# A change to a kernel

A Trainium2 kernel in Tile. Each change is traced through the code before it is run; then its result is given, and at the end why.

## The inputs

From the reference program:

~~~python
kernel_name = 'mk_macaron_d2_jaxref_r8_8a33c1'
~~~

The reference program's inputs, by name, type and shape:

~~~text
L0_attn_x: float32 [4, 512, 128]
L0_attn_in_proj_w: float32 [512, 128]
L0_attn_conv_w: float32 [256, 1, 4]
L0_attn_conv_b: float32 [256]
L0_attn_x_proj_w: float32 [33, 256]
L0_attn_dt_proj_w: float32 [256, 1]
L0_attn_dt_proj_b: float32 [256]
L0_attn_A_log: float32 [256, 16]
L0_attn_D: float32 [256]
L0_attn_out_proj_w: float32 [128, 256]
L0_ffn_w1_w: float32 [512, 128]
L0_ffn_w1_s: float32 [512]
L0_ffn_w2_w: float32 [512, 128]
L0_ffn_w2_s: float32 [512]
L0_ffn_h1_w: float32 [512, 512]
L0_ffn_h1_s: float32 [512]
L0_ffn_h2_w: float32 [512, 512]
L0_ffn_h2_s: float32 [512]
L0_ffn_w3_w: float32 [128, 512]
L0_ffn_w3_s: float32 [128]
L1_attn_Wq: float32 [128, 1024]
L1_attn_bq: float32 [1024]
L1_attn_Wkv: float32 [128, 256]
L1_attn_bkv: float32 [256]
L1_attn_Wo: float32 [1024, 128]
L1_ffn_gate_w: float32 [64, 128]
L1_ffn_gate_bias: float32 [64]
L1_ffn_Wg: float32 [64, 88, 128]
L1_ffn_Wu: float32 [64, 88, 128]
L1_ffn_Wd: float32 [64, 128, 88]
L1_ffn_Sg: float32 [176, 128]
L1_ffn_Su: float32 [176, 128]
L1_ffn_Sd: float32 [128, 176]
~~~

## The kernel

This version passes the check below. Parts that the changes do not touch are left out, as marked.

~~~python
from contextlib import ExitStack
import numpy as np
import concourse.bacc as bacc
import concourse.bass as bass
import concourse.tile as tile
from concourse import mybir
from concourse._compat import with_exitstack
from concourse.bass_utils import run_bass_kernel_spmd
from concourse.masks import make_identity
F32 = mybir.dt.float32
U32 = mybir.dt.uint32
AF = mybir.ActivationFunctionType
ALU = mybir.AluOpType
AX = mybir.AxisListType
PSUM = bass.MemoryType.PSUM
P = 128
NB, S, D = 4, 512, 128
NT = S // P
HID = 512
NH = HID // P
DI, NST, DCONV = 256, 16, 4
NC = DI // P
HEADS = 8
E, I, SI = 64, 88, 176
NG, EG, TOPG = 8, 8, 4
NF = E * I // P
# ... lines 27 to 35 stand in the diff
V_S1, V_S2, V_H1, V_H2, V_S3 = 0, 4, 8, 12, 16
V_CW, V_CB, V_DTB, V_DD, V_AL = 17, 25, 27, 29, 31
V_BQ, V_BK, NV = 63, 71, 72
@with_exitstack
def macaron(ctx: ExitStack, tc: tile.TileContext, a: dict, out: bass.AP):
    nc = tc.nc
    const = ctx.enter_context(tc.tile_pool(name="const", bufs=1))
    first_layer = ExitStack()
# ... lines 44 to 49 stand in the diff
        t = ps_aux.tile([P, S], F32, tag="aux", name="aux")
        return t[:parts]
    def acc(tag):
        return ps_acc.tile([P, S], F32, tag=tag, name=tag)
    def load(name, shape, pool=const, parts=1):
        t = pool.tile(shape, F32, tag=name, name=name)
        n = shape[1] // parts
        for i in range(parts):
            nc.sync.dma_start(out=t[:, i * n : (i + 1) * n], in_=a[name][:, i * n : (i + 1) * n])
        return t
    xs = []
# ... lines 61 to 72 left out
    xp_w = load("xp_w", [P, NC, 1 + 2 * NST], layer1)
    dt_w = load("dt_w", [1, DI], layer1)
    neg_a = layer1.tile([P, NR, NC, NQ], F32, tag="neg_a", name="neg_a")
    for m in range(NM):
        for c in range(NC):
            lo = V_AL + c * NST + m * NQ
            nc.sync.dma_start(
                out=neg_a[m * R : (m + 1) * R, :, c, :],
# ... lines 81 to 86 stand in the diff
    nc.gpsimd.memset(mean_w, 1.0 / D)
    eps = const.tile([P, 1], F32, tag="eps", name="eps")
    nc.gpsimd.memset(eps, EPS)
    ident = const.tile([P, P], F32, tag="ident", name="ident")
    make_identity(nc, ident)
    sum4 = layer1.tile([P, R], F32, tag="sum4", name="sum4")
    skip = layer1.tile([P, NC, P], F32, tag="skip", name="skip")
    half_s3 = layer1.tile([P, 1], F32, tag="half_s3", name="half_s3")
# ... lines 95 to 101 left out
    def col(i):
        return vec[:, i : i + 1]
# ... lines 104 to 112 left out
    def wait_for(first, then):
        tc.add_manual_dep(
            then.ins,
            first.ins.name,
            mybir.DependencyInfo(mybir.DependencyClass.Sync, mybir.DependencyReason.DATA),
            reason="order",
        )
# ... lines 120 to 126 left out
    def layernorm(b, out_pool=None):
        mu = aux()
        nc.tensor.matmul(mu, lhsT=mean_w, rhs=xs[b], start=True, stop=True)
        xm = ln.tile([P, S], F32, tag="xm", name="xm")
        nc.vector.tensor_tensor(xm, xs[b], mu, ALU.subtract)
        sq = ln.tile([P, S], F32, tag="sq", name="sq")
        nc.scalar.activation(sq, xm, AF.Square)
        var = aux()
        last = nc.tensor.matmul(var, lhsT=mean_w, rhs=sq, start=True, stop=True)
        rs = ln.tile([P, S], F32, tag="sq", name="rs")
# ... lines 137 to 143 stand in the diff
        ready = before_(0)
        for b in range(NB):
            now = ready
            if b + 1 < NB:
                ready = before_(b + 1)
            body(b, now)
    def early():
        return tc.high_priority(offset=EARLY)
    def ffn(pool, pair, b):
        def product(ps, i, w, h, c, n):
            cut = slice((2 * c + i) * P, (2 * c + i + 1) * P)
# ... lines 155 to 158 left out
                    rhs=h if n == 1 else h[:, k, :],
                    start=k == 0,
                    stop=k == n - 1,
                )
            return m
        def two():
            return pair.tile([P, 2, S], F32, tag="pair", name="pair")
# ... lines 166 to 184 stand in the diff
            nxt = pool.tile([P, NH, S], F32, tag="h", name="hn")
            both = [two(), two()]
            for c in range(NH // 2):
                product(both[c], 0, w, h, c, NH)
                yield
                last = product(both[c], 1, w, h, c, NH)
                if c:
                    with early():
                        for f in range(NH):
# ... lines 194 to 196 left out
                            if not f:
                                wait_for(last, act)
                yield
            h = nxt
        ps = two()[:, 0, :]
# ... lines 202 to 206 left out
    def mamba_first(pool, b, made):
        with early():
            xn = layernorm(b)
        yield
        xi = pool.tile([P, NC, S + DCONV - 1], F32, tag="inner", name="xi", bufs=1)
        nc.gpsimd.memset(xi[:, :, 0 : DCONV - 1], 0.0)
        with early():
            for c in range(NC):
                ps = aux()
                nc.tensor.matmul(ps, lhsT=in_w[:, c * P : (c + 1) * P], rhs=xn, start=True, stop=True)
                nc.scalar.copy(xi[:, c, DCONV - 1 :], ps)
        yield
        z = pool.tile([P, NC, S], F32, tag="z", name="z")
        xc = pool.tile([P, NC, S], F32, tag="xc", name="xc")
        cv = pool.tile([P, NC, S], F32, tag="wide", name="cv", bufs=1)
        with early():
            for c in range(NC):
                nc.vector.tensor_scalar_mul(cv[:, c, :], xi[:, c, 0:S], col(V_CW + c * DCONV))
                for k in range(1, DCONV):
                    nc.vector.scalar_tensor_tensor(
                        cv[:, c, :], xi[:, c, k : k + S], col(V_CW + c * DCONV + k), cv[:, c, :], ALU.mult, ALU.add
                    )
                nc.scalar.activation(xc[:, c, :], cv[:, c, :], AF.Silu, bias=col(V_CB + c))
            for c in range(NC):
                ps = aux()
                nc.tensor.matmul(ps, lhsT=in_w[:, DI + c * P : DI + (c + 1) * P], rhs=xn, start=True, stop=True)
                nc.scalar.activation(z[:, c, :], ps, AF.Silu)
        yield
        rows = pool.tile([1 + 2 * NST, S], F32, tag="rows", name="rows", bufs=1)
        ps = aux(1 + 2 * NST)
        with early():
            for k in range(NC):
                nc.tensor.matmul(ps, lhsT=xp_w[:, k, :], rhs=xc[:, k, :], start=k == 0, stop=k == NC - 1)
            nc.scalar.copy(rows, ps)
        kept = dram.tile([2 * NST, S], F32, tag="kept", name="kept")
        nc.sync.dma_start(out=kept, in_=rows[1:])
        yield
        both = pool.tile([P, NC, 2, S], F32, tag="both", name="both", bufs=1)
        e = pool.tile([P, NC, S + DCONV - 1], F32, tag="inner", name="e", bufs=1)[:, :, 0:S]
        with early():
            for c in range(NC):
                ps = aux()
                last = nc.tensor.matmul(
                    ps, lhsT=dt_w[:, c * P : (c + 1) * P], rhs=rows[0:1], start=True, stop=True
                )
                nc.scalar.activation(e[:, c, :], ps, AF.Abs, bias=col(V_DTB + c))
                nc.scalar.activation(both[:, c, 0, :], ps, AF.Relu, bias=col(V_DTB + c))
        yield
        u = pool.tile([P, NC, S], F32, tag="wide", name="u", bufs=1)
        spread = dram.tile([NC, P, 2, S], F32, tag="spread", name="spread")
        with early():
            table = ln_exp(last)
            for cs in (slice(0, 1), slice(1, 2)) if b == 0 else (slice(0, 2),):
                dt, dx = both[:, cs, 0, :], both[:, cs, 1, :]
                first = nc.scalar.activation(e[:, cs, :], e[:, cs, :], AF.Exp, scale=-1.0)
                after(table, first)
                nc.scalar.activation(dx, e[:, cs, :], AF.Ln, bias=1.0)
                nc.vector.tensor_scalar(u[:, cs, :], e[:, cs, :], 1.0, 1.0, ALU.add, ALU.subtract)
                nc.vector.tensor_sub(u[:, cs, :], e[:, cs, :], u[:, cs, :])
                nc.vector.tensor_add(u[:, cs, :], u[:, cs, :], dx)
                nc.vector.tensor_add(dt, dt, u[:, cs, :])
                nc.vector.tensor_mul(dx, dt, xc[:, cs, :])
                for c in range(cs.start, cs.stop):
                    nc.sync.dma_start(out=spread[c], in_=both[:, c])
        made[b] = z, xc, kept, spread, {}, {}
        yield
    def states(pool, b, made, pair):
        kept, _, bcs, _ = made[b][2:]
        t = pool.tile([P, 2, 2, S], F32, tag="bc", name="bc", bufs=3)
        by_m = kept.rearrange("(i m p q) t -> m p i (q t)", i=2, m=NM, p=2)
        for m in range(NM):
            nc.sync.dma_start(
                out=t[m * R : (m + 1) * R].rearrange("p i q t -> p i (q t)"),
                in_=by_m[m, pair].unsqueeze(0).to_broadcast([R, 2, 2 * S]),
            )
        bcs[2 * pair], bcs[2 * pair + 1] = t[:, :, 0, :], t[:, :, 1, :]
    def channels(pool, b, made, c, pair):
        _, spread, _, reps = made[b][2:]
# ... lines 285 to 290 left out
        reps[c, pair] = t
    def mamba_rest(pool, b, made):
        z, xc, _, _, bcs, reps = made[b]
        for c in range(NC):
            ys = acc("ys")
            nc.tensor.matmul(ys, lhsT=skip[:, c, :], rhs=xc[:, c, :], start=True, stop=False, skip_group_check=True)
            for pair in range(KP):
# ... lines 298 to 304 stand in the diff
                                    nc.scalar.activation(
                                        das[:, j, i, :], t[:, i, 0, :], AF.Exp,
                                        scale=neg_a[:, 2 * pair + i, c, q + j : q + j + 1],
                                    )
                    da, bc = das[:, q % 2], bcs[q]
                    h = pool.tile([P, 2, S], F32, tag="hs", name="hs", bufs=4)
                    nc.vector.tensor_mul(h, t[:, :, 1, :], bc[:, 0].unsqueeze(1).to_broadcast([P, 2, S]))
                    for i in range(2):
                        nc.vector.tensor_tensor_scan(h[:, i, :], da[:, i, :], h[:, i, :], 0.0, ALU.mult, ALU.add)
                    nc.vector.tensor_mul(h, h, bc[:, 1].unsqueeze(1).to_broadcast([P, 2, S]))
                    with early():
                        for i in range(2):
                            at = (2 * pair + i) * R
                            nc.tensor.matmul(
                                ys[at : at + R, :], lhsT=sum4, rhs=h[:, i, :], start=False,
                                stop=pair == KP - 1 and q == NQ - 1, skip_group_check=True,
                            )
                    if pair == KP - 1 and q == NQ - 1:
                        with early():
                            nc.vector.tensor_mul(z[:, c, :], z[:, c, :], ys)
                    yield
        ps = aux()
        with early():
            for k in range(NC):
# ... lines 329 to 358 stand in the diff
            for b in range(NB):
                rest = mamba_rest(pool, b, made)
                more = b + 1 < NB
                nxt = mamba_first(pool, b + 1, made) if more else iter(())
                for step in range(4 * NQ):
                    group, q = divmod(step, NQ)
                    if q == 0:
                        if group < 3:
                            channels(pool, b, made, *divmod(group + 1, KP))
                        elif more:
                            channels(pool, b + 1, made, 0, 0)
                            states(pool, b + 1, made, 0)
                    elif group == 3 and q == 2 and more:
                        states(pool, b + 1, made, 1)
# ... lines 373 to 647 stand in the diff
            for t, name in ((wg, "wg"), (wu, "wu"), (wd, "wd")):
                nc.sync.dma_start(out=t[:, cut], in_=a[name][:, cut])
        sg_w = load("sg_w", [P, SI], experts)
        su_w = load("su_w", [P, SI], experts)
        sd_w = load("sd_w", [I, 2, D], experts)
        wq = load("wq", [P, HEADS * D], experts)
        wkv = load("wkv", [P, 2 * D], experts)
        wo = load("wo", [P, HEADS, D], experts)
        pe = load("pe", [P, S], experts)
        mask = experts.tile([P, S], F32, tag="mask", name="mask")
        nc.gpsimd.memset(mask, 0.0)
# ... lines 659 to 671 stand in the diff
    ang = pos * freq[None, :].astype(np.float32)
    pe = np.zeros((S, D), np.float32)
    pe[:, 0::2] = np.sin(ang)
    pe[:, 1::2] = np.cos(ang)
    return pe.T
def _layout(x):
    def cols(v):
# ... lines 679 to 694 left out
    made = {
        "xT": x[m + "x"].reshape(-1, D).T,
        "vec": np.concatenate(vec, axis=1),
        "w1": x[f + "w1_w"].T,
        "w2": x[f + "w2_w"].T,
        "h1": rows(x[f + "h1_w"].T),
# ... lines 701 to 720 left out
        "before": np.tile((i[None, :NG] < i[:NG, None]).astype(np.float32).reshape(1, -1), (P, 1)),
# ... lines 722 to 732 left out
~~~

## The check

Each version is built for the chip and then run in the instruction-level simulator with its race detector on. The run must end, and the outputs must be finite and agree with the reference within bounds. A version can fail by a data race, a semaphore race, a deadlock, NaN or inf, wrong values, a read of memory that it has not written, or a refusal by the build. The simulator fills memory that was never written with NaN and refuses most reads of bytes that still belong to an earlier tile. Tile gives a tile its slot at its first write; tiles of one tag take their slots in the order in which the code first writes them, while other ready work may be reordered; a deadlock over slots is found when the kernel is built. The race detector takes semaphore waits and drains, with what follows from them, as order. Queue order serves between TensorE's matmuls and transposes, except in the row-tile case below; on another engine it does not order a compute instruction's write after an earlier compute instruction's read, whatever the distance. It also counts as data races, when nothing orders them, two engines on one PSUM bank and 32-partition quadrant, reads included; two matmuls from different row tiles of one tiling mode into one bank and quadrant; and two Pool instructions in which different Q7 cores both read or both write the same 16 partitions, the cores being counted from each operand's start partition. A wait on an engine's compute instruction covers its earlier compute instructions. Most reads of SBUF or PSUM bytes last written under another tensor's name are refused, padding included.

## Change 1, to the kernel above

~~~diff
--- before.py
+++ after.py
@@ -27,9 +27,11 @@
 NQ, NM, R = 4, 4, 32
 NR = P // R
 KP = NR // 2
+CHUNKS = NF + SI // I
+RING = 2
 EARLY = 3000
-FFN_STEPS = 12
-FILL = ((2, 1) * 7 + (1, 1), *[(0, 1, 1, 1) * 4] * 3)
+FFN_STEPS, ROUTE_STEPS, A_STEPS = 12, 15, 2 + NT + 4 * (HEADS + 1) + 1
+FFN_COST, MOE_COST, ROUTE_COST, STEP_COST = 4, 3, 0.3, (4.5, 4.7, 6.5, 6.5)
 EPS = 1e-5
 MASKED = -1e30
 LOWEST = -3.0e38
@@ -44,6 +46,8 @@
     layer1 = first_layer.enter_context(tc.tile_pool(name="layer1", bufs=1, side="right"))
     ln = ctx.enter_context(tc.tile_pool(name="ln", bufs=2))
     dram = ctx.enter_context(tc.tile_pool(name="dram", bufs=2, space=bass.MemoryType.DRAM))
+    pair = ctx.enter_context(tc.tile_pool(name="pair", bufs=2, space=PSUM))
+    mpool = ctx.enter_context(tc.tile_pool(name="moe", bufs=2))
     ps_acc = ctx.enter_context(tc.tile_pool(name="ps_acc", bufs=1, space=PSUM))
     ps_aux = ctx.enter_context(tc.tile_pool(name="ps_aux", bufs=2, space=PSUM))
     def aux(parts=P):
@@ -81,6 +85,10 @@
                 in_=a["vec"][:, lo : lo + NQ].rearrange("(k r) q -> r k q", k=NR),
             )
     out_w = load("out_w", [P, NC, D], layer1)
+    gate_w = load("gate_w", [P, E])
+    before = load("before", [P, NG * NG])
+    gate_b = const.tile([P, E], F32, tag="gate_b", name="gate_b")
+    nc.sync.dma_start(out=gate_b, in_=a["gate_b"].partition_broadcast(P))
     for b in range(2, NB):
         nc.sync.dma_start(out=xs[b], in_=a["xT"][:, b * S : (b + 1) * S])
     mean_w = const.tile([P, P], F32, tag="mean_w", name="mean_w")
@@ -137,7 +145,7 @@
         table = ln_exp(last)
         after(table, nc.scalar.activation(rs, var, AF.Ln, bias=eps))
         nc.scalar.activation(rs, rs, AF.Exp, scale=-0.5)
-        xn = (out_pool or ln).tile([P, S], F32, tag="xn", name="xn", bufs=3 if out_pool else 2)
+        xn = (out_pool or ln).tile([P, S], F32, tag="xn", name="xn", bufs=2)
         nc.vector.tensor_mul(xn, xm, rs)
         return xn
     def staged(before_, body):
@@ -166,19 +174,18 @@
         with early():
             xn = layernorm(b)
         yield
-        h = pool.tile([P, NH, S], F32, tag="h", name="h")
+        h = pool.tile([P, NH, S], F32, tag="h", name="h", bufs=2)
         for c in range(NH // 2):
             p1, p2 = two(), two()
             for ps, w in ((p1, w1), (p2, w2)):
                 for i in range(2):
                     product(ps, i, w, xn, c, 1)
-            g = pool.tile([P, 2, S], F32, tag="g", name="g", bufs=1)
             with early():
                 for i in range(2):
                     f = 2 * c + i
-                    nc.scalar.activation(g[:, i, :], p1[:, i, :], AF.Silu, scale=col(V_S1 + f))
+                    nc.scalar.activation(h[:, f, :], p1[:, i, :], AF.Silu, scale=col(V_S1 + f))
                     nc.vector.scalar_tensor_tensor(
-                        h[:, f, :], p2[:, i, :], col(V_S2 + f), g[:, i, :], ALU.mult, ALU.mult
+                        h[:, f, :], p2[:, i, :], col(V_S2 + f), h[:, f, :], ALU.mult, ALU.mult
                     )
             yield
         for w, v in ((h1, V_H1), (h2, V_H2)):
@@ -298,7 +305,7 @@
                 t = reps.pop((c, pair))
                 for q in range(NQ):
                     if q % 2 == 0:
-                        das = pool.tile([P, 2, 2, S], F32, tag="da", name="da", bufs=3)
+                        das = pool.tile([P, 2, 2, S], F32, tag="da", name="da", bufs=2)
                         with early():
                             for j in range(2):
                                 for i in range(2):
@@ -329,30 +336,298 @@
                 nc.tensor.matmul(ps, lhsT=out_w[:, k, :], rhs=z[:, k, :], start=k == 0, stop=k == NC - 1)
             nc.vector.tensor_add(xs[b], xs[b], ps)
         yield
-    def first_half(fpool, pair):
-        made = {}
+    def rt(shape, name):
+        return mpool.tile(shape, F32, tag=name, name=name, bufs=1)
+    def route(b):
+        xn = layernorm(b, mpool)
+        yield
+        ps = aux()[:, 0 : NT * E]
+        for t in range(NT):
+            nc.tensor.matmul(
+                ps[:, t * E : (t + 1) * E], lhsT=xn[:, t * P : (t + 1) * P], rhs=gate_w, start=True, stop=True
+            )
+        sc = rt([P, NT, E], "sc")
+        nc.scalar.activation(sc.rearrange("p t e -> p (t e)"), ps, AF.Sigmoid)
+        ch = rt([P, NT, E], "ch")
+        nc.vector.tensor_add(ch, sc, gate_b.unsqueeze(1).to_broadcast([P, NT, E]))
+        yield
+        q = NT * NG
+        g = ch.rearrange("p t (g e) -> p (t g) e", e=EG)
+        w = EG // 2
+        hi, lo = rt([P, q, w], "hi4"), rt([P, q, w], "lo4")
+        nc.vector.tensor_tensor(hi, g[:, :, 0:w], g[:, :, w:], ALU.max)
+        nc.vector.tensor_tensor(lo, g[:, :, 0:w], g[:, :, w:], ALU.min)
+        while w > 1:
+            w //= 2
+            mx, mn, ml = rt([P, q, w], f"hi{w}"), rt([P, q, w], f"mn{w}"), rt([P, q, w], f"lo{w}")
+            nc.vector.tensor_tensor(mx, hi[:, :, 0:w], hi[:, :, w:], ALU.max)
+            nc.vector.tensor_tensor(mn, hi[:, :, 0:w], hi[:, :, w:], ALU.min)
+            nc.vector.tensor_tensor(ml, lo[:, :, 0:w], lo[:, :, w:], ALU.max)
+            nc.vector.tensor_tensor(ml, ml, mn, ALU.max)
+            hi, lo = mx, ml
+            yield
+        gs = rt([P, NT, NG], "gs")
+        nc.vector.tensor_add(gs.rearrange("p t g -> p (t g)"), hi[:, :, 0], lo[:, :, 0])
+        full = [P, NT, NG, NG]
+        other, own = gs.unsqueeze(2).to_broadcast(full), gs.unsqueeze(3).to_broadcast(full)
+        gt, eq = rt(full, "gt"), rt(full, "eq")
+        nc.vector.tensor_tensor(gt, other, own, ALU.is_gt)
+        nc.vector.tensor_tensor(eq, other, own, ALU.is_equal)
+        yield
+        earlier = before.rearrange("p (i j) -> p i j", j=NG).unsqueeze(1).to_broadcast(full)
+        nc.vector.tensor_tensor(eq, eq, earlier, ALU.mult)
+        nc.vector.tensor_tensor(gt, gt, eq, ALU.add)
+        yield
+        rank = rt([P, NT, NG], "rank")
+        nc.vector.tensor_reduce(rank, gt, AX.X, ALU.add)
+        gm = rt([P, NT, NG], "gm")
+        nc.vector.tensor_single_scalar(gm, rank, float(TOPG), ALU.is_lt)
+        mk = rt([P, NT, E], "mk")
+        nc.gpsimd.memset(mk, 0.0)
+        nc.vector.copy_predicated(
+            mk.rearrange("p t (g e) -> p t g e", e=EG),
+            gm.bitcast(U32).unsqueeze(3).to_broadcast([P, NT, NG, EG]),
+            ch.rearrange("p t (g e) -> p t g e", e=EG),
+        )
+        yield
+        top = rt([P, NT, 8], "top")
+        rest = rt([P, NT, E], "rest")
+        for t in range(NT):
+            nc.vector.max(top[:, t, :], mk[:, t, :])
+            nc.vector.match_replace(rest[:, t, :], top[:, t, :], mk[:, t, :], LOWEST)
+            yield
+        w8 = rest
+        nc.vector.tensor_tensor(w8, rest, mk, ALU.not_equal)
+        nc.vector.tensor_mul(w8, w8, sc)
+        tot = rt([P, NT], "tot")
+        yield
+        nc.vector.tensor_reduce(tot, w8, AX.X, ALU.add)
+        nc.vector.tensor_scalar_add(tot, tot, 1e-20)
+        inv = rt([P, NT], "inv")
+        nc.vector.reciprocal(inv, tot)
+        nc.vector.tensor_scalar_mul(inv, inv, 2.5)
+        two = rt([P, NT, E, 2], "two")
+        nc.vector.tensor_tensor(
+            two,
+            w8.unsqueeze(3).to_broadcast([P, NT, E, 2]),
+            inv.unsqueeze(2).unsqueeze(3).to_broadcast([P, NT, E, 2]),
+            ALU.mult,
+        )
+        yield
+        pt = aux()
+        for t in range(NT):
+            nc.tensor.transpose(
+                pt[:, t * P : (t + 1) * P], two[:, t].rearrange("p e j -> p (e j)"), ident
+            )
+        rw = mpool.tile([P, S], F32, tag="rw", name="rw", bufs=2)
+        nc.scalar.copy(rw, pt)
+        routed[b] = xn, rw
+        yield
+    def moe(b, store, jobs):
+        xn, rw = routed.pop(b)
+        po = acc("po")
+        late = []
+        def down(n, w, h):
+            nc.tensor.matmul(po, lhsT=w, rhs=h, start=n == 0, stop=n == CHUNKS - 1)
+        for n in range(CHUNKS):
+            wg_, wu_, wd_, m, by_route = jobs(n)
+            pgu = pair.tile([P, 2, S], F32, tag="pair", name="pair")[:m]
+            pg, pu = pgu[:, 0, :], pgu[:, 1, :]
+            nc.tensor.matmul(pg, lhsT=wg_, rhs=xn, start=True, stop=True)
+            nc.tensor.matmul(pu, lhsT=wu_, rhs=xn, start=True, stop=True)
+            g = mpool.tile([P, S], F32, tag="g", name="g", bufs=4)[:m]
+            nc.scalar.activation(g, pg, AF.Silu)
+            if by_route:
+                nc.vector.tensor_mul(g, g, rw)
+            nc.vector.tensor_mul(g, g, pu)
+            late.append((n, wd_, g))
+            if len(late) > 1:
+                down(*late.pop(0))
+            yield
+        down(*late.pop(0))
+        nc.vector.scalar_tensor_tensor(xs[b], po, 0.5, xs[b], ALU.mult, ALU.add)
+        if store:
+            nc.sync.dma_start(out=out[:, b * S : (b + 1) * S], in_=xs[b])
+        yield
+    def attention(pool, b):
+        scale = 1.0 / float(np.sqrt(D))
+        xn = layernorm(b, pool)
+        yield
+        kt = pool.tile([P, S], F32, tag="kt", name="kt")
+        ps = aux()
+        nc.tensor.matmul(ps, lhsT=wkv[:, 0:D], rhs=xn, start=True, stop=True)
+        nc.vector.scalar_tensor_tensor(kt, ps, col(V_BK), pe, ALU.add, ALU.add)
+        vt = pool.tile([P, S], F32, tag="vt", name="vt", bufs=1)
+        ps = aux()
+        nc.tensor.matmul(ps, lhsT=wkv[:, D:], rhs=xn, start=True, stop=True)
+        nc.vector.tensor_scalar_add(vt, ps, bv)
+        yield
+        vo = pool.tile([P, NT, HEADS, D], F32, tag="vo", name="vo", bufs=1)
+        half = HEADS // 2
+        for j in range(NT):
+            for i in range(2):
+                hs = slice(i * half, (i + 1) * half)
+                ps = aux()
+                nc.tensor.matmul(ps, lhsT=vt[:, j * P : (j + 1) * P], rhs=wo[:, hs, :], start=True, stop=True)
+                nc.scalar.copy(vo[:, j, hs, :], ps)
+            yield
+        po = acc("ys")
+        def query(h):
+            ps = aux()
+            nc.tensor.matmul(ps, lhsT=wq[:, h * D : (h + 1) * D], rhs=xn, start=True, stop=True)
+            q = pool.tile([P, S], F32, tag="q", name="q")
+            nc.vector.scalar_tensor_tensor(q, ps, col(V_BQ + h), pe, ALU.add, ALU.add)
+            return q
+        def scores(q, i, sc, low):
+            n = (i + 1) * P
+            nc.tensor.matmul(sc, lhsT=q[:, i * P : n], rhs=kt[:, 0:n], start=True, stop=True)
+            p = pool.tile([P, n], F32, tag=f"p{i}", name=f"p{i}")
+            last = nc.vector.tensor_tensor_reduce(
+                p, sc, mask[:, S - n :], -scale, -LOWEST, ALU.add, ALU.min, low[:, i : i + 1]
+            )
+            return p, last
+        def softmax(p, low, last):
+            tot = pool.tile([P, NT], F32, tag="a_tot", name="a_tot")
+            inv = pool.tile([P, NT], F32, tag="a_inv", name="a_inv")
+            with early():
+                for i in range(NT):
+                    e = nc.scalar.activation(
+                        p[i], p[i], AF.Exp, bias=low[:, i : i + 1], scale=-1.0, accum_out=tot[:, i : i + 1]
+                    )
+                    for t in last:
+                        wait_for(t, e)
+            nc.vector.reciprocal(inv, tot)
+            for i in range(NT):
+                nc.vector.tensor_scalar_mul(p[i], p[i], inv[:, i : i + 1])
+        def turn(p, pt, lo, tiles):
+            ps = aux()
+            o = 0
+            for j in tiles:
+                for i in range(j, NT):
+                    nc.tensor.transpose(ps[:, o : o + P], p[i][:, j * P : (j + 1) * P], ident)
+                    o += P
+            if lo:
+                nc.vector.tensor_copy(pt[:, lo : lo + o], ps[:, 0:o])
+            else:
+                nc.scalar.copy(pt[:, lo : lo + o], ps[:, 0:o])
+        def values(h, pt):
+            for j, lo in ((0, 0), (1, S), (2, S + 4 * P), (3, S + 3 * P)):
+                n = S - j * P
+                nc.tensor.matmul(
+                    po[:, j * P :],
+                    lhsT=vo[:, j, h, :],
+                    rhs=pt[:, lo : lo + n],
+                    start=h == 0 and j == 0,
+                    stop=h == HEADS - 1 and j == NT - 1,
+                    skip_group_check=True,
+                )
+        was = None
+        q = query(0)
+        for h in range(HEADS + 1):
+            now = None
+            if h < HEADS:
+                low = pool.tile([P, NT], F32, tag="a_low", name="a_low")
+                now, last = {}, {}
+            if was is not None:
+                pt = pool.tile([P, S + 6 * P], F32, tag="pt", name="pt")
+            if now is not None:
+                now[3], last[3] = scores(q, 3, aux(), low)
+            if was is not None:
+                turn(was, pt, 0, (0,))
+            yield
+            if now is not None:
+                ps = aux()
+                now[0], last[0] = scores(q, 0, ps[:, 0:P], low)
+                now[2], last[2] = scores(q, 2, ps[:, P:], low)
+            if was is not None:
+                turn(was, pt, S, (1, 3))
+            yield
+            if now is not None:
+                now[1], last[1] = scores(q, 1, aux()[:, 0 : 2 * P], low)
+                softmax(now, low, last.values())
+            if was is not None:
+                turn(was, pt, S + 4 * P, (2,))
+            yield
+            if h + 1 < HEADS:
+                q = query(h + 1)
+            if was is not None:
+                values(h - 1, pt)
+            was = now
+            yield
+        nc.vector.tensor_add(xs[b], xs[b], po)
+        yield
+    routed = {}
+    def streamed(spool):
+        held = {}
+        def fetch(i):
+            t = spool.tile([P, 3, RING, P], F32, tag="w", name="w")
+            if i < NF // RING:
+                for j, name in enumerate(("wg", "wu", "wd")):
+                    nc.sync.dma_start(out=t[:, j], in_=a[name][:, i * RING : (i + 1) * RING])
+            else:
+                flat = t.rearrange("p j n d -> p j (n d)")
+                for j, name in enumerate(("sg_w", "su_w")):
+                    nc.sync.dma_start(out=flat[:, j, 0:SI], in_=a[name])
+                nc.sync.dma_start(out=t[:I, 2], in_=a["sd_w"])
+            held[i] = t
+        def jobs(n):
+            i, k = divmod(n, RING)
+            if k == 0:
+                if n == 0:
+                    fetch(0)
+                    fetch(1)
+                if (i + 2) * RING < CHUNKS + RING - 1:
+                    fetch(i + 2)
+                held.pop(i - 1, None)
+            t = held[i]
+            if n < NF:
+                return t[:, 0, k], t[:, 1, k], t[:, 2, k], P, True
+            flat = t.rearrange("p j n d -> p j (n d)")
+            part = slice(k * I, (k + 1) * I)
+            return flat[:, 0, part], flat[:, 1, part], t[:I, 2, k], I, False
+        return jobs
+    def resident(n):
+        if n < NF:
+            return wg[:, n, :], wu[:, n, :], wd[:, n, :], P, True
+        part = slice((n - NF) * I, (n - NF + 1) * I)
+        return sg_w[:, part], su_w[:, part], sd_w[:, n - NF, :], I, False
+    def first_half(fpool, spool):
+        made, done = {}, set()
         before_ = [ffn(fpool, pair, b) for b in range(NB)]
+        second = [ffn(fpool, pair, b) for b in range(NB)]
+        moe0 = moe(0, False, streamed(spool))
+        routing = route(0)
         def go(steps, n=1):
             for _ in range(n):
                 next(steps, None)
-        order = [f for b in range(1, NB) for f in [before_[b]] * FFN_STEPS]
-        second = [ffn(fpool, pair, b) for b in range(NB - 1)]
-        order += [f for f in second for _ in range(FFN_STEPS)]
-        at = 0
-        def filler(n):
-            nonlocal at
-            for f in order[at : at + n]:
-                next(f)
-            at += n
+        def mixed(*parts):
+            at = sorted(((i + 0.5) / n, j) for j, (_, n) in enumerate(parts) for i in range(n))
+            return [parts[j][0] for _, j in at]
+        F, M, X = FFN_COST, MOE_COST, ROUTE_COST
+        cost = {id(moe0): M, id(routing): X}
+        order = mixed((before_[2], FFN_STEPS)) + [before_[3]] * 6 + [second[0]] * FFN_STEPS
+        order += mixed((before_[3], FFN_STEPS - 6), (routing, ROUTE_STEPS))
+        order += mixed((moe0, 18), (second[1], FFN_STEPS)) + mixed((moe0, CHUNKS - 17), (second[2], FFN_STEPS))
+        at, spent, due = 0, 0.0, 0.0
+        def filler(until):
+            nonlocal at, spent
+            while at < len(order) and spent < until:
+                f = order[at]
+                for b in range(NB):
+                    assert f is not second[b] or b in done
+                next(f, None)
+                spent += cost.get(id(f), F)
+                at += 1
         go(before_[0], 4)
         prepare()
-        filler(1)
+        go(before_[1])
         go(before_[0], FFN_STEPS - 4)
         with tc.tile_pool(name="mamba", bufs=2) as pool:
             first = mamba_first(pool, 0, made)
             for step in range(6):
                 go(first)
-                filler(2)
+                go(before_[1], 2)
+            go(before_[1], FFN_STEPS)
             states(pool, 0, made, 0)
             channels(pool, 0, made, 0, 0)
             states(pool, 0, made, 1)
@@ -373,275 +648,25 @@
                     go(rest)
                     if step % 2 == 0:
                         go(nxt)
-                    filler(FILL[b][step])
+                    due += STEP_COST[b]
+                    filler(due)
                 go(rest)
-            filler(len(order) - at)
-    def second_half(mpool, pair):
-        pool = None
-        def rt(shape, name):
-            return mpool.tile(shape, F32, tag=name, name=name, bufs=1)
-        def route(b):
-            xn = layernorm(b, mpool)
-            yield
-            ps = aux()[:, 0 : NT * E]
-            for t in range(NT):
-                nc.tensor.matmul(
-                    ps[:, t * E : (t + 1) * E], lhsT=xn[:, t * P : (t + 1) * P], rhs=gate_w, start=True, stop=True
-                )
-            sc = rt([P, NT, E], "sc")
-            nc.scalar.activation(sc.rearrange("p t e -> p (t e)"), ps, AF.Sigmoid)
-            ch = rt([P, NT, E], "ch")
-            nc.vector.tensor_add(ch, sc, gate_b.unsqueeze(1).to_broadcast([P, NT, E]))
-            yield
-            q = NT * NG
-            g = ch.rearrange("p t (g e) -> p (t g) e", e=EG)
-            w = EG // 2
-            hi, lo = rt([P, q, w], "hi4"), rt([P, q, w], "lo4")
-            nc.vector.tensor_tensor(hi, g[:, :, 0:w], g[:, :, w:], ALU.max)
-            nc.vector.tensor_tensor(lo, g[:, :, 0:w], g[:, :, w:], ALU.min)
-            while w > 1:
-                w //= 2
-                mx, mn, ml = rt([P, q, w], f"hi{w}"), rt([P, q, w], f"mn{w}"), rt([P, q, w], f"lo{w}")
-                nc.vector.tensor_tensor(mx, hi[:, :, 0:w], hi[:, :, w:], ALU.max)
-                nc.vector.tensor_tensor(mn, hi[:, :, 0:w], hi[:, :, w:], ALU.min)
-                nc.vector.tensor_tensor(ml, lo[:, :, 0:w], lo[:, :, w:], ALU.max)
-                nc.vector.tensor_tensor(ml, ml, mn, ALU.max)
-                hi, lo = mx, ml
-                yield
-            gs = rt([P, NT, NG], "gs")
-            nc.vector.tensor_add(gs.rearrange("p t g -> p (t g)"), hi[:, :, 0], lo[:, :, 0])
-            full = [P, NT, NG, NG]
-            other, own = gs.unsqueeze(2).to_broadcast(full), gs.unsqueeze(3).to_broadcast(full)
-            gt, eq = rt(full, "gt"), rt(full, "eq")
-            nc.vector.tensor_tensor(gt, other, own, ALU.is_gt)
-            nc.vector.tensor_tensor(eq, other, own, ALU.is_equal)
-            yield
-            earlier = before.rearrange("p (i j) -> p i j", j=NG).unsqueeze(1).to_broadcast(full)
-            nc.vector.tensor_tensor(eq, eq, earlier, ALU.mult)
-            nc.vector.tensor_tensor(gt, gt, eq, ALU.add)
-            yield
-            rank = rt([P, NT, NG], "rank")
-            nc.vector.tensor_reduce(rank, gt, AX.X, ALU.add)
-            gm = rt([P, NT, NG], "gm")
-            nc.vector.tensor_single_scalar(gm, rank, float(TOPG), ALU.is_lt)
-            mk = rt([P, NT, E], "mk")
-            nc.gpsimd.memset(mk, 0.0)
-            nc.vector.copy_predicated(
-                mk.rearrange("p t (g e) -> p t g e", e=EG),
-                gm.bitcast(U32).unsqueeze(3).to_broadcast([P, NT, NG, EG]),
-                ch.rearrange("p t (g e) -> p t g e", e=EG),
-            )
-            yield
-            top = rt([P, NT, 8], "top")
-            rest = rt([P, NT, E], "rest")
-            for t in range(NT):
-                nc.vector.max(top[:, t, :], mk[:, t, :])
-                nc.vector.match_replace(rest[:, t, :], top[:, t, :], mk[:, t, :], LOWEST)
-                yield
-            w8 = rt([P, NT, E], "w8")
-            nc.vector.tensor_tensor(w8, rest, mk, ALU.not_equal)
-            nc.vector.tensor_mul(w8, w8, sc)
-            tot = rt([P, NT], "tot")
-            yield
-            nc.vector.tensor_reduce(tot, w8, AX.X, ALU.add)
-            nc.vector.tensor_scalar_add(tot, tot, 1e-20)
-            inv = rt([P, NT], "inv")
-            nc.vector.reciprocal(inv, tot)
-            nc.vector.tensor_scalar_mul(inv, inv, 2.5)
-            two = rt([P, NT, E, 2], "two")
-            nc.vector.tensor_tensor(
-                two,
-                w8.unsqueeze(3).to_broadcast([P, NT, E, 2]),
-                inv.unsqueeze(2).unsqueeze(3).to_broadcast([P, NT, E, 2]),
-                ALU.mult,
-            )
-            yield
-            pt = aux()
-            for t in range(NT):
-                nc.tensor.transpose(
-                    pt[:, t * P : (t + 1) * P], two[:, t].rearrange("p e j -> p (e j)"), ident
-                )
-            rw = mpool.tile([P, S], F32, tag="rw", name="rw", bufs=2)
-            nc.scalar.copy(rw, pt)
-            routed[b] = xn, rw
-            yield
-        def moe(b, store):
-            xn, rw = routed.pop(b)
-            po = acc("po")
-            jobs = [(wg[:, c, :], wu[:, c, :], wd[:, c, :], P, True) for c in range(NF)]
-            for j in range(SI // I):
-                cut = slice(j * I, (j + 1) * I)
-                jobs.append((sg_w[:, cut], su_w[:, cut], sd_w[:, j, :], I, False))
-            late = []
-            def down(n, w, h):
-                nc.tensor.matmul(po, lhsT=w, rhs=h, start=n == 0, stop=n == len(jobs) - 1)
-            for n, (wg_, wu_, wd_, m, by_route) in enumerate(jobs):
-                pgu = pair.tile([P, 2, S], F32, tag="pair", name="pair")[:m]
-                pg, pu = pgu[:, 0, :], pgu[:, 1, :]
-                nc.tensor.matmul(pg, lhsT=wg_, rhs=xn, start=True, stop=True)
-                nc.tensor.matmul(pu, lhsT=wu_, rhs=xn, start=True, stop=True)
-                g = mpool.tile([P, S], F32, tag="g", name="g", bufs=3)[:m]
-                nc.scalar.activation(g, pg, AF.Silu)
-                if by_route:
-                    gr = mpool.tile([P, S], F32, tag="gr", name="gr")
-                    nc.vector.tensor_mul(gr, g, rw)
-                    g = gr
-                h = mpool.tile([P, S], F32, tag="h", name="h", bufs=3)[:m]
-                nc.vector.tensor_mul(h, g, pu)
-                late.append((n, wd_, h))
-                if len(late) > 1:
-                    down(*late.pop(0))
-                yield
-            down(*late.pop(0))
-            nc.vector.scalar_tensor_tensor(xs[b], po, 0.5, xs[b], ALU.mult, ALU.add)
-            if store:
-                nc.sync.dma_start(out=out[:, b * S : (b + 1) * S], in_=xs[b])
-        def attention(b):
-            scale = 1.0 / float(np.sqrt(D))
-            xn = layernorm(b, pool)
-            yield
-            kt = pool.tile([P, S], F32, tag="kt", name="kt")
-            ps = aux()
-            nc.tensor.matmul(ps, lhsT=wkv[:, 0:D], rhs=xn, start=True, stop=True)
-            nc.vector.scalar_tensor_tensor(kt, ps, col(V_BK), pe, ALU.add, ALU.add)
-            vt = pool.tile([P, S], F32, tag="vt", name="vt", bufs=1)
-            ps = aux()
-            nc.tensor.matmul(ps, lhsT=wkv[:, D:], rhs=xn, start=True, stop=True)
-            nc.vector.tensor_scalar_add(vt, ps, bv)
-            yield
-            vo = pool.tile([P, NT, HEADS, D], F32, tag="vo", name="vo", bufs=1)
-            half = HEADS // 2
-            for j in range(NT):
-                for i in range(2):
-                    hs = slice(i * half, (i + 1) * half)
-                    ps = aux()
-                    nc.tensor.matmul(ps, lhsT=vt[:, j * P : (j + 1) * P], rhs=wo[:, hs, :], start=True, stop=True)
-                    nc.scalar.copy(vo[:, j, hs, :], ps)
-                yield
-            po = acc("ys")
-            def query(h):
-                ps = aux()
-                nc.tensor.matmul(ps, lhsT=wq[:, h * D : (h + 1) * D], rhs=xn, start=True, stop=True)
-                q = pool.tile([P, S], F32, tag="q", name="q")
-                nc.vector.scalar_tensor_tensor(q, ps, col(V_BQ + h), pe, ALU.add, ALU.add)
-                return q
-            def scores(q, i, sc, low):
-                n = (i + 1) * P
-                nc.tensor.matmul(sc, lhsT=q[:, i * P : n], rhs=kt[:, 0:n], start=True, stop=True)
-                p = pool.tile([P, n], F32, tag=f"p{i}", name=f"p{i}")
-                last = nc.vector.tensor_tensor_reduce(
-                    p, sc, mask[:, S - n :], -scale, -LOWEST, ALU.add, ALU.min, low[:, i : i + 1]
-                )
-                return p, last
-            def softmax(p, low, last):
-                tot = pool.tile([P, NT], F32, tag="a_tot", name="a_tot")
-                inv = pool.tile([P, NT], F32, tag="a_inv", name="a_inv")
-                with early():
-                    for i in range(NT):
-                        e = nc.scalar.activation(
-                            p[i], p[i], AF.Exp, bias=low[:, i : i + 1], scale=-1.0, accum_out=tot[:, i : i + 1]
-                        )
-                        for t in last:
-                            wait_for(t, e)
-                nc.vector.reciprocal(inv, tot)
-                for i in range(NT):
-                    nc.vector.tensor_scalar_mul(p[i], p[i], inv[:, i : i + 1])
-            def turn(p, pt, lo, tiles):
-                ps = aux()
-                o = 0
-                for j in tiles:
-                    for i in range(j, NT):
-                        nc.tensor.transpose(ps[:, o : o + P], p[i][:, j * P : (j + 1) * P], ident)
-                        o += P
-                if lo:
-                    nc.vector.tensor_copy(pt[:, lo : lo + o], ps[:, 0:o])
-                else:
-                    nc.scalar.copy(pt[:, lo : lo + o], ps[:, 0:o])
-            def values(h, pt):
-                for j, lo in ((0, 0), (1, S), (2, S + 4 * P), (3, S + 3 * P)):
-                    n = S - j * P
-                    nc.tensor.matmul(
-                        po[:, j * P :],
-                        lhsT=vo[:, j, h, :],
-                        rhs=pt[:, lo : lo + n],
-                        start=h == 0 and j == 0,
-                        stop=h == HEADS - 1 and j == NT - 1,
-                        skip_group_check=True,
-                    )
-            was = None
-            q = query(0)
-            for h in range(HEADS + 1):
-                now = None
-                if h < HEADS:
-                    low = pool.tile([P, NT], F32, tag="a_low", name="a_low")
-                    now, last = {}, {}
-                if was is not None:
-                    pt = pool.tile([P, S + 6 * P], F32, tag="pt", name="pt")
-                if now is not None:
-                    now[3], last[3] = scores(q, 3, aux(), low)
-                if was is not None:
-                    turn(was, pt, 0, (0,))
-                yield
-                if now is not None:
-                    ps = aux()
-                    now[0], last[0] = scores(q, 0, ps[:, 0:P], low)
-                    now[2], last[2] = scores(q, 2, ps[:, P:], low)
-                if was is not None:
-                    turn(was, pt, S, (1, 3))
-                yield
-                if now is not None:
-                    now[1], last[1] = scores(q, 1, aux()[:, 0 : 2 * P], low)
-                    softmax(now, low, last.values())
-                if was is not None:
-                    turn(was, pt, S + 4 * P, (2,))
-                yield
-                if h + 1 < HEADS:
-                    q = query(h + 1)
-                if was is not None:
-                    values(h - 1, pt)
-                was = now
-                yield
-            nc.vector.tensor_add(xs[b], xs[b], po)
-            yield
-        def side_by_side(main, n, others, total):
-            rest = (None for o in others for _ in o)
-            done = 0
-            for step, _ in enumerate(main, 1):
-                while done * n < step * total:
-                    next(rest, None)
-                    done += 1
-            for _ in rest:
-                pass
-        routed = {}
-        a_len, r_len = 2 + NT + 4 * (HEADS + 1) + 1, 15
-        chunks = NF + SI // I
-        plan = [
-            (0, False, [(route, 1)]),
-            (1, False, [(route, 2)]),
-            (2, False, [(route, 3), (attention, 0)]),
-            (3, False, [(route, 0), (attention, 1)]),
-            (0, True, [(route, 1), (attention, 2)]),
-            (1, True, [(route, 2), (attention, 3)]),
-            (2, True, [(route, 3)]),
-            (3, True, []),
-        ]
-        for _ in route(0):
+                done.add(b)
+        return order[at:], second[NB - 1]
+    def side_by_side(main, n, others, total):
+        rest = (None for o in others for _ in o)
+        done = 0
+        for step, _ in enumerate(main, 1):
+            while done * n < step * total:
+                next(rest, None)
+                done += 1
+        for _ in rest:
             pass
-        yield
-        for b, store, others in plan:
-            if pool is None and attention in [f for f, _ in others]:
-                pool = ctx.enter_context(tc.tile_pool(name="attention", bufs=2))
-            total = sum(a_len if f is attention else r_len for f, _ in others)
-            side_by_side(moe(b, store), chunks, [f(i) for f, i in others], total)
-    pair = ctx.enter_context(tc.tile_pool(name="pair", bufs=2, space=PSUM))
     with first_layer:
-        fpool = first_layer.enter_context(tc.tile_pool(name="ffn", bufs=3, side="right"))
-        first_half(fpool, pair)
+        fpool = first_layer.enter_context(tc.tile_pool(name="ffn", bufs=2, side="right"))
+        spool = first_layer.enter_context(tc.tile_pool(name="stream", bufs=3, side="right"))
+        left, last_ffn = first_half(fpool, spool)
         experts = ctx.enter_context(tc.tile_pool(name="experts", bufs=1))
-        gate_w = load("gate_w", [P, E], experts)
-        before = load("before", [P, NG * NG], experts)
-        gate_b = experts.tile([P, E], F32, tag="gate_b", name="gate_b")
-        nc.sync.dma_start(out=gate_b, in_=a["gate_b"].partition_broadcast(P))
         wg, wu, wd = (experts.tile([P, NF, P], F32, tag=n, name=n) for n in ("wg", "wu", "wd"))
         for i in range(8):
             cut = slice(NF * i // 8, NF * (i + 1) // 8)
@@ -659,13 +684,26 @@
         nc.sync.dma_start(out=mask[:, S - P :], in_=a["mask"])
         bv = experts.tile([P, 1], F32, tag="bv", name="bv")
         nc.sync.dma_start(out=bv, in_=a["bv"].unsqueeze(1))
-        mpool = ctx.enter_context(tc.tile_pool(name="moe", bufs=2))
-        rest = second_half(mpool, pair)
-        for _ in ffn(fpool, pair, NB - 1):
+        for f in left:
+            next(f, None)
+        for _ in last_ffn:
             pass
-        next(rest)
-    for _ in rest:
-        pass
+        for _ in route(1):
+            pass
+    pool = ctx.enter_context(tc.tile_pool(name="attention", bufs=2))
+    plan = [
+        (1, False, [(route, 2), (attention, 0)]),
+        (2, False, [(route, 3), (attention, 1)]),
+        (3, False, [(route, 0), (attention, 2)]),
+        (0, True, [(route, 1), (attention, 3)]),
+        (1, True, [(route, 2)]),
+        (2, True, [(route, 3)]),
+        (3, True, []),
+    ]
+    for b, store, others in plan:
+        total = sum(A_STEPS if f is attention else ROUTE_STEPS for f, _ in others)
+        steps = [f(pool, i) if f is attention else f(i) for f, i in others]
+        side_by_side(moe(b, store, resident), CHUNKS, steps, total)
 def _positions():
     pos = np.arange(S, dtype=np.float32)[:, None]
     freq = np.exp(np.float32(-np.log(10000.0)) * np.arange(0, D, 2, dtype=np.float32) / np.float32(D))
~~~

### Trace

1. Hunks in order.
 - Constants: `FILL` is replaced by cost tables; `CHUNKS` = 44 + 2 = 46, `RING` = 2.
 - Pools: `pair` (PSUM, 2 bufs) and `mpool` now open early.
 - `gate_w`, `before` and `gate_b` move to `const`. Tag `xn` goes to `bufs=2`.
 - `ffn`: tag `h` is set to `bufs=2` (the pool was 3 and is now 2); tag `g` is removed and SiLU writes into `h`.
 - Tag `da` goes from 3 bufs to 2.
 - `route`, `moe` and `attention` move to outer level. `w8` becomes `rest`; `g` is multiplied in place.
 - New `streamed` ring: tag `w`, 3 bufs of [P,3,2,128].
 - `first_half` gets a new `order` and a cost-driven `filler`.
 - The tail hands over `left` and `last_ffn`; `plan` loses its first entry.

2. Constants and PSUM. `pair` has 2 bufs of [P,2,512] fp32, which is 2 × 2 banks = 4. `acc` tags `ys` and `po` take 1 each and `aux` takes 2. The sum is 8, the Trainium skill's bank count per partition.

3. In-place `h` in the gating. `activation(h[:, f, :], p1...)`, then `scalar_tensor_tensor(h[:, f, :], p2, col, h[:, f, :])`. Is the Vector op reading two PSUM tensors? `p2` is PSUM and `h` is SBUF, so there is one. Tile orders the write before the read through the tile's access history. Closed.

4. In-place `g` and `rest`. `tensor_tensor(w8, rest, mk, ALU.not_equal)` has output equal to an input at the same addresses, element by element, so each element is read before its own write. `g` for the shared chunks is `[:88]` and is written by the activation over those partitions before use. Closed.

5. Ring indices. Tiles needed are i = 0..22, since n = 45 gives i = 22.
 - At n = 0: `fetch(0)`, `fetch(1)`, then 4 < 47 gives `fetch(2)`, filling three slots.
 - At n = 2: `fetch(3)` needs tile 0's slot, while `down(1)` still reads tile 0 and stands later in the code. `down(1)` needs chunk 1's `g` and `po`, nothing of tile 3, so it can go ahead and free the slot.
 - At i = 20: `fetch(22)` loads the shared weights.
 - At i = 21: 46 < 47 gives `fetch(23)`, a second copy that nobody reads. It is superfluous and harmless.
 - Shared views: `flat[:, 0, 88:176]` lies in the written 0:176; `t[:88, 2, k]` is written by the `sd_w` DMA. Closed.

6. Step counts of `ffn`. Yields: layernorm 1; gating c = 0, 1 gives 2 and 3; first hidden layer 4 and 5 (c = 0), then 6 and 7 (c = 1); second layer 8 to 11; the end falls in lines left out, and `FFN_STEPS` = 12 fits. At yield 6, `product(both[1], 0, ...)` has been issued. `both[1]`'s other half, and the activations under `if c:` that read `both`, come only before yield 7. Their target line is left out, but `h = nxt` leaves them as the only writer of `nxt`.

7. Filler by hand.
 - b = 0: due reaches 16 × 4.5 = 72. `before_[2]` spends 48 and six steps of `before_[3]` spend 24, so the filler stops at exactly 72. `second[0]` is not touched before `done.add(0)`.
 - b = 1: due is 147.2. `second[0]` takes spent to 120. The rest of `before_[3]` is mixed with routing: its last step starts at 144.2 and leaves 148.2, so batch 3 is ready for `mamba_first` in b = 2.
 - b = 2: due is 251.2. One routing step gives 148.5; 18 moe steps and 12 of `second[1]` give 250.5; one moe step gives 253.5. `second[2]` is the next entry and waits for b = 3.
 - moe0 gets 18 + 29 = 47 steps, its 46 + 1 yields. The assertions hold.

8. The order itself: `[before_[3]] * 6 + [second[0]] * FFN_STEPS`, with the remaining six of `before_[3]` afterwards. Can `second[0]` run while `before_[3]` is parked at yield 6? The slots at that point in code order:
 - `pair`: `both[0]` is complete and `both[1]` half written, so 2 of 2 slots are taken. Each is released only after the activations before yield 7.
 - `h`: `before_[3]`'s `h` holds one of two slots. Its last readers are products in step 7.
 
 `second[0]` step 2 writes `p1` and `p2`, which need both `pair` slots.

9. Could the scheduler pull step 7 of `before_[3]` ahead to free them? Its matmul into `both[1]` is ready. Its activations write `hn`, a new tile of tag `h`. In the code, first writes under tag `h` run: `before_[3].h`, `second[0].h`, `second[0].hn` (first layer), `second[0].hn` (second layer), `before_[3].hn`. First writes of one tag keep code order, so `before_[3].hn` must come after `second[0].h`. `second[0].h` is written from `p1`, `p1` needs the release of `both[0]`, and that release needs the activations that write `before_[3].hn`. The circle closes.

10. Is there a second way out through `h` alone? Suppose `second[0].h` had its values: it takes the second `h` slot. Then `second[0].hn` needs a third, because `before_[3].h` is held until step 7's product, and `second[0].h` until its own second-layer input exists. The matmul of step 7 can be pulled forward and frees `before_[3].h` only once its products are done; that would let `hn` in. So the `h` count alone is not fatal; the `pair` holding is. Both slots are taken at yield 6.

11. Compare the other mixtures. `second[1]` with moe0 also parks with `both` open. There the competing tile is `pgu`, whose readers write tag `g` in `mpool`, and no other generator writes tag `h` in between; the activations of `second[1]` can move ahead. No circle. `before_[1]` run once before `before_[0]` finishes only does a layernorm, touching no `pair` slot.

12. Space in the mamba phase. Moving `mpool` (about 27 KB) and adding the ring (9216 B) cost more than the 12288 + 8192 B freed in `ffn` and `da`. The total comes near 208 KiB, but lines 61 to 72 and 285 to 290, with the weights and the replica tile's buffers, are left out. The sum cannot be formed.

13. Forecast: the certain fault is the slot circle of step 9. It does not depend on timing, and it is found when the kernel is built. The space total stays possible but unproved, and no race or wrong value was found ahead of it. The expectation is a deadlock.

Verdict before the run: it deadlocks (chance of passing: 6 in 100).

### Result

The version deadlocked.

~~~text
DeadlockException: Deadlock detected!
Tile mk_2551 (needed by I-2552, InstMemset from kernel.py::386) is waiting for a slot of tag 'mk' (without tag= or offset=, a tile's tag is its name) of pool 'moe' (bufs=1); all of that tag's slots are held by mk_1207.
Tile w_1397 (needed by I-1398, InstDMACopy from kernel.py::566) is waiting for a slot of tag 'w' (without tag= or offset=, a tile's tag is its name) of pool 'stream' (bufs=3); all of that tag's slots are held by w_1318, w_1322, w_1326.
Tile pair_863 (needed by I-865, InstMatmult from kernel.py::164) is waiting for a slot of tag 'pair' (without tag= or offset=, a tile's tag is its name) of pool 'pair' (bufs=2); all of that tag's slots are held by pair_772, pair_773.
If the tiles on a line above must be live at the same time, raise bufs= for their tag or give some of them another tag.
  line 767, in kernel: with tile.TileContext(nc) as tc:
~~~

## Trying a fix

Step 9 found this circle: `pair_772` and `pair_773` are likely parked `before_[3]`'s `both`, and `pair_863` `second[0]`'s `p1`. The `mk` and `w` lines likely follow. Finishing `before_[3]` first also spares the two `h` slots, which parking at yield 3 or 7 would exhaust.

~~~diff
--- before.py
+++ after.py
@@ -606,6 +606,6 @@
         F, M, X = FFN_COST, MOE_COST, ROUTE_COST
         cost = {id(moe0): M, id(routing): X}
-        order = mixed((before_[2], FFN_STEPS)) + [before_[3]] * 6 + [second[0]] * FFN_STEPS
-        order += mixed((before_[3], FFN_STEPS - 6), (routing, ROUTE_STEPS))
+        order = mixed((before_[2], FFN_STEPS), ) + [before_[3]] * FFN_STEPS + [second[0]] * FFN_STEPS
+        order += [routing] * ROUTE_STEPS
         order += mixed((moe0, 18), (second[1], FFN_STEPS)) + mixed((moe0, CHUNKS - 17), (second[2], FFN_STEPS))
         at, spent, due = 0, 0.0, 0.0
~~~

No `ffn` generator now starts while another holds `pair` or `h` slots. `before_[3]` still pauses at 72, but only `mamba` work, which uses neither tag, intervenes. `second[0]` starts at 96 and ends at 144, after `done.add(0)`; routing ends at 148.5 as before, so the later assertions hold. Slot sizes are unchanged. The unproved space total near 208 KiB, and the `moe0` mixtures never yet scheduled past this fault, are the remaining risks; passing is somewhat likelier than not. Chance of passing: 66 in 100.

The patched version passed the check.

The run confirms that whole FFN runs remove the `pair` circle. The patch cures it and gives up mixing `before_[3]` with routing; it was not run on a chip. "which parking at yield 3 or 7 would exhaust" is false: printed readers of `h` finish before `hn` is written, so `hn` can take that slot. "No `ffn` generator now starts" is false too: `before_[1]` runs its layernorm while `before_[0]` is parked at yield 4.

## Why change 1 failed

Tile's slot rule and the code's order decide it: tiles of one tag get their slots in the order in which the code first writes them, so a parked generator's later tiles stand behind all those of the same tag that the generator run meanwhile writes. A tile that it holds must therefore not depend on such a later tile for its release where the tiles in front of that one in turn wait for the held slot. The earlier kernel kept to this by finishing each FFN generator before it went on with the next, but for the layernorm of `before_[1]`, which takes no slot of `pair` or `h`.

On a chip. The build stops while the instructions are being ordered, so no program exists and nothing reaches a chip.

The trace in hindsight. The forecast holds, and one step has a false part, step 10. Steps 8 and 9 decided it. Recounted: `FILL` replacement sums 72, 147.2 and 251.2; 148.2 spent after the last `before_[3]` step; 47 moe steps; ring 9216 B. All agree. Step 10's conclusion is right: with two `h` slots the count alone does not block at yield 6. Its premise is not borne out: it holds `second[0].h` until its second-layer input exists and so asks for a third slot, but the printed last readers of that `h` are the first-layer products (lines 194 to 196 are left out). Steps 6, 8 and 12 lean on left-out lines. Step 12's "near 208 KiB" is a guess, and the first message named only slots; the patched version passed without changing a tile size or a buffer count, so the space did suffice. The message also lists `mk` and `w`, which the trace did not forecast as stuck; they are likely consequences, and neither tag needed a change in the patched version.

To carry over. When a change interleaves generators that share pool tags, list for each parking point the slots still held and ask two things: whether their release needs a write to a tile of a tag whose next first write, in code order, belongs to the generator run meanwhile, and whether that write in turn waits for one of the held slots. Both together close a circle.
